# A change to a kernel

A Trainium2 kernel in Tile for eight cores. Each change is traced through the code before it is run; then its result is given, and at the end why.

## The inputs

From the reference program:

~~~python
kernel_name = 'mk_decoder_preln_d1_seqx_r4_d61a82'
~~~

The reference program's inputs, by name, type and shape, before any split over the cores:

~~~text
x: bfloat16 [8, 100, 256]
ctx_768: bfloat16 [8, 361, 192]
L0_attn_a_logit: bfloat16 [256]
L0_attn_W_dx: bfloat16 [272, 256]
L0_attn_b_dx: bfloat16 [256]
L0_attn_W_x: bfloat16 [272, 256]
L0_attn_b_x: bfloat16 [256]
L0_attn_W_gx: bfloat16 [256, 256]
L0_attn_b_gx: bfloat16 [256]
L0_attn_W_ga: bfloat16 [256, 256]
L0_attn_b_ga: bfloat16 [256]
L0_attn_W_o: bfloat16 [256, 256]
L0_attn_b_o: bfloat16 [256]
L0_xattn_Wq: bfloat16 [256, 256]
L0_xattn_bq: bfloat16 [256]
L0_xattn_Wk: bfloat16 [192, 256]
L0_xattn_bk: bfloat16 [256]
L0_xattn_Wv: bfloat16 [192, 256]
L0_xattn_bv: bfloat16 [256]
L0_xattn_Wo: bfloat16 [256, 256]
L0_xattn_bo: bfloat16 [256]
L0_ffn_Wg: bfloat16 [256, 8]
L0_ffn_bg: bfloat16 [8]
L0_ffn_W1: bfloat16 [8, 256, 1024]
L0_ffn_b1: bfloat16 [8, 1024]
L0_ffn_W2: bfloat16 [8, 1024, 256]
L0_ffn_b2: bfloat16 [8, 256]
~~~

## The kernel

This version passes the check below.

~~~python
import numpy as np
import ml_dtypes
import concourse.bass as bass
from concourse import mybir
AF = mybir.ActivationFunctionType
OP = mybir.AluOpType
AX = mybir.AxisListType
BF = mybir.dt.bfloat16
F32 = mybir.dt.float32
U32 = mybir.dt.uint32
T = 100
D = 256
KV = 361
DC = 192
ET = mybir.EngineType
H = 8
E = 8
F = 1024
CAP = 240
GROUPS = [list(range(8))]
def input_shard_spec():
    ax = ("core_a", "core_b", "hbm")
    return {"x": (ax, None, None), "ctx_768": (ax, None, None)}
def _consts():
    c = np.zeros((128, 456), np.float32)
    c[:, 0:128] = np.eye(128)
    for t in range(T):
        c[:t, 128 + t] = 1.0
    pos = np.arange(T)[:, None]
    div = np.exp(np.arange(0, 16, 2) * (-np.log(10000.0) / 16))
    pe = np.zeros((T, 16))
    pe[:, 0::2] = np.sin(pos * div)
    pe[:, 1::2] = np.cos(pos * div)
    c[0:16, 228:328] = pe.T / 100.0
    c[16:18, 228:328] = 1.0
    c[:, 328:456] = 1.0
    return c.astype(ml_dtypes.bfloat16)
def _rank_masks():
    m = np.zeros((8, 8, T), np.float32)
    for p in range(8):
        m[p, :p, :] = 1.0
    return m.astype(ml_dtypes.bfloat16)
def kernel(tc, ins, outs):
    nc = tc.nc
    out = outs[0]
    w = {k.replace("L0_", ""): v for k, v in ins.items()}
    cst_d = nc.inline_tensor(_consts(), name="cst_tab")
    msk_d = nc.inline_tensor(_rank_masks(), name="msk_tab")
    order = tc.manual_schedule(engines={ET.PE, ET.Activation, ET.DVE, ET.SP, ET.Pool})
    with tc.sbuf_pool(name="sb", bufs=1) as sb, tc.psum_pool(name="ps", bufs=1) as pp, order:
        def S(shape, dt=BF, name=None):
            return sb.tile(shape, dt, name=name)
        def P(bank, shape, dt=F32, name=None, off=0):
            return pp.tile(shape, dt, name=name, offset=bank * 2048 + off)
        def mm(o, l, r, start, stop, **kw):
            return nc.tensor.matmul(o, l, r, start=start, stop=stop, **kw)
        def col(v):
            return v[:].rearrange("(a p) -> p a", p=128)
        def row(v):
            return v[:].rearrange("(a n) -> a n", a=1)
        zt = S([128, 512], BF, "zt")
        nc.vector.memset(zt[:], 0.0)
        wxa = S([128, 256], BF, "wxa")
        nc.vector.memset(wxa[:], 0.0)
        wda = S([128, 256], BF, "wda")
        nc.vector.memset(wda[:], 0.0)
        brow = S([128, 776], BF, "brow")
        nc.vector.memset(brow[:], 0.0)
        vb1 = S([128, 128], BF, "vb1")
        nc.vector.memset(vb1[:], 0.0)
        b2 = S([128, D], BF, "b2")
        nc.vector.memset(b2[:], 0.0)
        eps = S([T, 1], F32, "eps")
        nc.vector.memset(eps[:], 1e-5)
        half = S([128, 1], F32, "half")
        nc.vector.memset(half[:], 0.5)
        nhalf = S([128, 1], F32, "nhalf")
        nc.vector.memset(nhalf[:], -0.5)
        quart = S([128, 1], F32, "quart")
        nc.vector.memset(quart[:], 0.25)
        x_sb = S([T, D], BF, "x_sb")
        nc.sync.dma_start(out=x_sb[:], in_=w["x"][0])
        al = S([128, 2], BF, "al")
        nc.scalar.dma_start(out=al[:], in_=col(w["attn_a_logit"]))
        cst = S([128, 456], BF, "cst")
        nc.scalar.dma_start(out=cst[:], in_=cst_d[:])
        ident = cst[:, 0:128]
        strict = cst[:T, 128:228]
        pet = cst[:, 228:328]
        ones = cst[:, 328:456]
        def load2(eng, name, rows, cols, p=128):
            t = S([p, rows // p, cols], BF, name + "_sb")
            eng.dma_start(out=t[:], in_=w[name][0:rows, :].rearrange("(a p) c -> p a c", p=p))
            return t
        W1 = [S([128, 2, F], BF, f"W1_{e}") for e in range(E)]
        W2 = [S([128, 8, D], BF, f"W2_{e}") for e in range(E)]
        paced = []
        def wload(o, i):
            d = nc.sync.dma_start(out=o, in_=i)
            if len(paced) >= 5:
                tc.add_manual_dep(d.ins, paced[-5].ins.name,
                                  mybir.DependencyInfo(mybir.DependencyClass.Sync, mybir.DependencyReason.DATA),
                                  reason="keep the DMA queues short")
            paced.append(d)
        def load_w1(e):
            for q in range(2):
                wload(W1[e][:, :, q * 512:(q + 1) * 512],
                      w["ffn_W1"][e][:, q * 512:(q + 1) * 512].rearrange("(a p) f -> p a f", p=128))
        def load_w2(e):
            for q in range(2):
                wload(W2[e][:, q * 4:(q + 1) * 4, :],
                      w["ffn_W2"][e][q * 512:(q + 1) * 512, :].rearrange("(a p) d -> p a d", p=128))
        Wx = load2(nc.sync, "attn_W_x", 256, 256)
        Wgx = load2(nc.sync, "attn_W_gx", 256, 256)
        Wga = load2(nc.sync, "attn_W_ga", 256, 256)
        nc.sync.dma_start(out=brow[0:1, 0:256], in_=row(w["attn_b_gx"]))
        nc.sync.dma_start(out=brow[0:1, 256:512], in_=row(w["attn_b_ga"]))
        Wk = load2(nc.sync, "xattn_Wk", 192, 256, 96)
        Wq = load2(nc.sync, "xattn_Wq", 256, 256)
        ctx = S([128, 3, DC], BF, "ctx")
        nc.sync.dma_start(out=ctx[:, 0:2, :], in_=w["ctx_768"][0, 0:256, :].rearrange("(a p) c -> p a c", p=128))
        nc.sync.dma_start(out=ctx[:105, 2, :], in_=w["ctx_768"][0, 256:361, :])
        Wdx = load2(nc.sync, "attn_W_dx", 256, 256)
        Wo_r = load2(nc.sync, "attn_W_o", 256, 256)
        load_w1(0)
        nc.sync.dma_start(out=vb1[0:64, :], in_=w["ffn_b1"][:, :].rearrange("e (a p) -> (e a) p", p=128))
        Wv = load2(nc.sync, "xattn_Wv", 192, 256, 96)
        Wg = load2(nc.sync, "ffn_Wg", 256, E)
        Wo = load2(nc.sync, "xattn_Wo", 256, 256)
        load_w2(0)
        nc.sync.dma_start(out=b2[0:E, :], in_=w["ffn_b2"][:, :])
        for e in range(1, E - 2):
            load_w1(e)
            load_w2(e)
        load_w1(E - 2)
        load_w1(E - 1)
        load_w2(E - 2)
        load_w2(E - 1)
        nc.gpsimd.dma_start(out=wxa[0:16, :], in_=w["attn_W_x"][256:272, :])
        nc.gpsimd.dma_start(out=wxa[16:17, :], in_=row(w["attn_b_x"]))
        wps = [P(7, [128, 512], F32, "warm_ps")]
        def warm(n, cols=512):
            for _ in range(n):
                mm(wps[-1][:, :cols], zt[:, :128], zt[:, :cols], True, True)
        def stats(src, nm):
            st = S([T, 6], F32, nm + "_st")
            nc.vector.bn_stats(st[:], src)
            mv = S([T, 2], F32, nm + "_mv")
            nc.vector.bn_aggr(mv[:], st[:])
            return mv
        def rstd_act(mv, nm):
            lv = S([T, 1], F32, nm + "_lv")
            nc.scalar.activation(lv[:], mv[:, 1:2], AF.Sqrt, bias=eps[:])
            rs = S([T, 1], F32, nm + "_rs")
            nc.vector.reciprocal(rs[:], lv[:])
            return rs
        def apply(src, mv, rs, nm):
            o = S([T, D], BF, nm)
            nc.vector.tensor_scalar(o[:], src, mv[:, 0:1], rs[:], OP.subtract, OP.mult)
            return o
        def transpose2(src, bank, nm):
            tp = P(bank, [128, 2, T], BF, nm + "_tp")
            for j in range(2):
                nc.tensor.transpose(tp[:, j, :], src[:, j * 128:(j + 1) * 128], ident[:T, :T])
            dst = S([128, 2, T], BF, nm + "_T")
            nc.vector.tensor_copy(dst[:], tp[:])
            return dst
        warm(8)
        mv1 = stats(x_sb[:], "ln1")
        rs1 = S([T, 1], F32, "ln1_rs")
        lv1 = S([T, 1], F32, "lv1")
        nc.gpsimd.tensor_scalar(lv1[:], mv1[:, 1:2], 1e-5, None, OP.add)
        nc.gpsimd.tensor_tensor(rs1[:], lv1[:], nhalf[:T, :], OP.pow)
        tha = S([128, 2], F32, "tha")
        nc.scalar.activation(tha[:], al[:], AF.Tanh, scale=0.5)
        aexph = S([128, 2], F32, "aexph")
        nc.vector.tensor_scalar(aexph[:], tha[:], 0.25, 0.25, OP.mult, OP.add)
        xn1 = apply(x_sb[:], mv1, rs1, "xn1")
        sx2 = S([128, 2], F32, "sx2")
        nc.vector.scalar_tensor_tensor(sx2[:], aexph[:], -4.0, aexph[:], OP.mult, OP.mult)
        nc.vector.tensor_scalar(sx2[:], sx2[:], 1.0, 0.0, OP.add, OP.max)
        sxh = S([128, 2], F32, "sxh")
        nc.gpsimd.tensor_tensor(sxh[:], sx2[:], half[:].to_broadcast([128, 2]), OP.pow)
        nc.gpsimd.dma_start(out=wda[0:16, :], in_=w["attn_W_dx"][256:272, :])
        nc.gpsimd.dma_start(out=wda[16:17, :], in_=row(w["attn_b_dx"]))
        nc.gpsimd.dma_start(out=wda[17:18, :], in_=row(w["attn_b_o"]))
        bqT = S([128, 2], BF, "bqT")
        nc.gpsimd.dma_start(out=bqT[:], in_=col(w["xattn_bq"]))
        bvT = S([128, 2], BF, "bvT")
        nc.gpsimd.dma_start(out=bvT[:], in_=col(w["xattn_bv"]))
        nc.gpsimd.dma_start(out=brow[0:1, 512:768], in_=row(w["xattn_bo"]))
        nc.gpsimd.dma_start(out=brow[0:1, 768:776], in_=row(w["ffn_bg"]))
        msk = S([128, T], BF, "msk")
        nc.gpsimd.memset(msk[:], 0.0)
        call = S([128, 16], BF, "call")
        nc.gpsimd.memset(call[:], 0.0)
        gsb = S([T, 128], BF, "gsb")
        nc.gpsimd.memset(gsb[:], 0.0)
        pid = nc.gpsimd.partition_id()
        spid = nc.sync.partition_id()
        nc.gpsimd.dma_start(out=msk[0:8, :], in_=msk_d[bass.ds(pid, 1), :, :].rearrange("a r t -> (a r) t"))
        identf = S([128, 128], F32, "identf")
        nc.gpsimd.tensor_copy(identf[:], ident)
        xT1 = transpose2(xn1, 1, "x1")
        xhp = P(2, [128, 2, T], F32, "xhp")
        for j in range(2):
            cs = slice(j * 128, (j + 1) * 128)
            mm(xhp[:, j, :], wxa[:, cs], pet, True, False)
            mm(xhp[:, j, :], Wx[:, 0, cs], xT1[:, 0, :], False, False)
            mm(xhp[:, j, :], Wx[:, 1, cs], xT1[:, 1, :], False, True)
        wkTp = P(6, [128, 2, DC], BF, "wkTp")
        for a in range(2):
            for b in range(2):
                nc.tensor.transpose(wkTp[:, b, a * 96:(a + 1) * 96], Wk[:, a, b * 128:(b + 1) * 128], ident[:96, :96])
        wkT = S([128, 2, DC], BF, "wkT")
        xh = S([128, 2, T], BF, "xh")
        nc.vector.tensor_tensor(xh[:], xhp[:], sxh[:].unsqueeze(2).to_broadcast([128, 2, T]), OP.mult)
        nc.vector.tensor_copy(wkT[:], wkTp[:])
        gp = P(3, [128, 4, T], F32, "gp")
        for g, Wt in enumerate((Wgx, Wga)):
            for j in range(2):
                o = gp[:, g * 2 + j, :]
                mm(o, brow[:, g * 256 + j * 128:g * 256 + (j + 1) * 128], ones[:, :T], True, False)
                mm(o, Wt[:, 0, j * 128:(j + 1) * 128], xh[:, 0, :], False, False)
                mm(o, Wt[:, 1, j * 128:(j + 1) * 128], xh[:, 1, :], False, True)
        wqTp = P(5, [128, 2, 256], BF, "wqTp")
        for a in range(2):
            for b in range(2):
                nc.tensor.transpose(wqTp[:, b, a * 128:(a + 1) * 128], Wq[:, a, b * 128:(b + 1) * 128], ident)
        wqT = S([128, 2, 256], BF, "wqT")
        nc.vector.tensor_copy(wqT[:], wqTp[:])
        Ap = P(0, [96, 2, 256], F32, "Ap")
        for a in range(2):
            for j in range(2):
                mm(Ap[:, a, :], wkT[:, j, a * 96:(a + 1) * 96], wqT[:, j, :], j == 0, j == 1)
        sc = float(1.0 / np.sqrt(32.0))
        Ahi = S([96, 2, 256], BF, "Ahi")
        Alo = S([96, 2, 256], BF, "Alo")
        th = S([128, 4, T], F32, "th")
        nc.scalar.activation(th[:], gp[:], AF.Tanh, scale=0.5)
        ag = S([128, 2, T], F32, "ag")
        nc.vector.scalar_tensor_tensor(ag[:], th[:, 2:4, :], 1.0, aexph[:].unsqueeze(2).to_broadcast([128, 2, T]), OP.add, OP.mult)
        a2 = S([128, 2, T], F32, "a2")
        nc.vector.tensor_tensor(a2[:], ag[:], ag[:], OP.mult)
        om = S([128, 2, T], F32, "om")
        nc.scalar.activation(om[:], a2[:], AF.Sqrt, bias=quart[:], scale=-0.25)
        xg = S([128, 2, T], F32, "xg")
        nc.vector.scalar_tensor_tensor(xg[:], th[:, 0:2, :], 1.0, xh[:], OP.add, OP.mult)
        nc.vector.tensor_scalar(Ahi[:], Ap[:], sc, None, OP.mult)
        rows = [128, 128, 105]
        cTp = P(6, [96, 2, 384], BF, "cTp")
        for a in range(2):
            for t in range(3):
                n = rows[t]
                nc.tensor.transpose(cTp[:, a, t * 128:t * 128 + n], ctx[:n, t, a * 96:(a + 1) * 96], ident[:n, :n])
        cT = S([96, 2, KV], BF, "cT")
        ap_ = P(4, [T, D], F32, "attn_ps")
        mm(ap_[:], xT1[:, 0, :], Wdx[:, 0, :], True, False)
        mm(ap_[:], xT1[:, 1, :], Wdx[:, 1, :], False, False)
        nc.vector.tensor_tensor(xg[:], om[:], xg[:], OP.mult)
        nc.scalar.copy(cT[:], cTp[:, :, 0:KV])
        wps.append(P(1, [128, 512], F32, "warm1"))
        warm(3)
        hs = S([128, 2, T], BF, "hs")
        for j in range(2):
            nc.vector.tensor_tensor_scan(hs[:, j, :], ag[:, j, :], xg[:, j, :], 0.0, OP.mult, OP.add)
        Mhi = S([128, 2, KV], BF, "Mhi")
        Mlo = S([128, 2, KV], BF, "Mlo")
        mps = [P(5 + j, [128, KV], F32, f"mp{j}") for j in range(2)]
        def m_part(A, first, last):
            for j in range(2):
                for a in range(2):
                    mm(mps[j][:], A[:, a, j * 128:(j + 1) * 128], cT[:, a, :], first and a == 0, last and a == 1)
        m_part(Ahi, True, False)
        nc.vector.scalar_tensor_tensor(Alo[:], Ap[:], sc, Ahi[:], OP.mult, OP.subtract)
        mm(ap_[:], pet, wda[:], False, False)
        mm(ap_[:], hs[:, 0, :], Wo_r[:, 0, :], False, False)
        mm(ap_[:], hs[:, 1, :], Wo_r[:, 1, :], False, True)
        up = P(2, [96, 2], F32, "up")
        for a in range(2):
            for j in range(2):
                mm(up[:, a:a + 1], wkT[:, j, a * 96:(a + 1) * 96], bqT[:, j:j + 1], j == 0, j == 1)
        u = S([96, 2], BF, "u")
        nc.scalar.mul(u[:], up[:], sc)
        m_part(Alo, False, True)
        wvTp = P(2, [128, 2, DC], BF, "wvTp")
        for a in range(2):
            for b in range(2):
                nc.tensor.transpose(wvTp[:, b, a * 96:(a + 1) * 96], Wv[:, a, b * 128:(b + 1) * 128], ident[:96, :96])
        sp = P(3, [T, KV], F32, "sp")
        for a in range(2):
            mm(sp[:], u[:, a:a + 1].to_broadcast([96, T]), cT[:, a, :], a == 0, False)
        b1p = P(0, [128, 128], BF, "b1p")
        nc.tensor.transpose(b1p[:], vb1[:], ident)
        rp = P(7, [128, 2, 8], F32, "rp")
        mm(rp[:, 0, :], ones, Wg[:, 0, :], True, False)
        mm(rp[:, 0, :], ones, Wg[:, 1, :], False, True)
        mm(rp[:T, 1, :], ones[:, :T], brow[:, 768:776], True, True)
        warm(2)
        x1 = S([T, D], F32, "x1")
        nc.vector.scalar_tensor_tensor(x1[:], ap_[:], 0.5, x_sb[:], OP.mult, OP.add)
        nc.scalar.copy(Mhi[:, 0, :], mps[0][:])
        nc.scalar.copy(Mhi[:, 1, :], mps[1][:])
        mv2 = stats(x1[:], "ln2")
        def mlo(j):
            nc.vector.tensor_tensor(Mlo[:, j, :], mps[j][:], Mhi[:, j, :], OP.subtract)
        lv2 = S([T, 1], F32, "lv2")
        nc.scalar.activation(lv2[:], mv2[:, 1:2], AF.Sqrt, bias=eps[:])
        wvT = S([128, 2, DC], BF, "wvT")
        nc.scalar.copy(wvT[:], wvTp[:])
        mlo(0)
        rs2 = S([T, 1], F32, "rs2")
        nc.vector.reciprocal(rs2[:], lv2[:])
        xn2 = apply(x1[:], mv2, rs2, "xn2")
        mlo(1)
        xT2 = transpose2(xn2, 1, "x2")
        Bp = P(2, [96, 2, 256], F32, "Bp")
        for a in range(2):
            for j in range(2):
                mm(Bp[:, a, :], wvT[:, j, a * 96:(a + 1) * 96], Wo[:, j, :], j == 0, j == 1)
        Bm = S([96, 2, 256], BF, "Bm")
        nc.vector.tensor_copy(Bm[:], Bp[:])
        for m in (Mhi, Mlo):
            for j in range(2):
                mm(sp[:], xT2[:, j, :], m[:, j, :], False, m is Mlo and j == 1)
        bop = P(4, [T, D], F32, "bop")
        mm(bop[:], ones[:, :T], brow[:, 512:768], True, False)
        for j in range(2):
            mm(bop[:], bvT[:, j:j + 1].to_broadcast([128, T]), Wo[:, j, :], False, j == 1)
        VW = S([128, 3, D], BF, "VW")
        vps = [P(5, [128, 2, D], F32, "vp01"), P(6, [128, D], F32, "vp2")]
        for t in range(3):
            n = rows[t]
            o = vps[0][:n, t, :] if t < 2 else vps[1][:n, :]
            for a in range(2):
                mm(o, cT[:, a, t * 128:t * 128 + n], Bm[:, a, :], a == 0, a == 1)
        wps.append(P(7, [128, 512], F32, "warm2"))
        warm(2)
        nmax = S([T, 1], F32, "nmax")
        nc.vector.tensor_reduce(nmax[:], sp[:], AX.X, OP.max, negate=True)
        pr = S([T, KV], BF, "pr")
        ssum = S([T, 1], F32, "ssum")
        nc.scalar.activation(pr[:], sp[:], AF.Exp, bias=nmax[:], accum_out=ssum[:])
        x1b = S([T, D], F32, "x1b")
        nc.vector.tensor_tensor(x1b[:], bop[:], x1[:], OP.add)
        nc.scalar.copy(VW[:, 0:2, :], vps[0][:])
        nc.scalar.copy(VW[:105, 2, :], vps[1][:105, :])
        b1 = S([128, 64], F32, "b1")
        nc.vector.tensor_copy(b1[:], b1p[:, 0:64])
        Wgc = S([128, 2, E], F32, "Wgc")
        nc.vector.scalar_tensor_tensor(Wgc[:], rp[:, 0:1, :].to_broadcast([128, 2, E]), -1.0 / D, Wg[:], OP.mult, OP.add)
        bgb = S([T, E], F32, "bgb")
        nc.vector.tensor_copy(bgb[:], rp[:T, 1, :])
        rsum = S([T, 1], F32, "rsum")
        nc.vector.reciprocal(rsum[:], ssum[:])
        pTp = P(1, [128, 3, T], BF, "pTp")
        pT = S([128, 3, T], BF, "pT")
        for t in range(3):
            n = rows[t]
            nc.tensor.transpose(pTp[:n, t, :], pr[:, t * 128:t * 128 + n], ident[:T, :T])
        nc.vector.tensor_copy(pT[:, 0:2, :], pTp[:, 0:2, :])
        nc.vector.tensor_copy(pT[:105, 2, :], pTp[:105, 2, :])
        warm(2)
        op_ = P(0, [T, D], F32, "xo_ps")
        for t in range(3):
            n = rows[t]
            mm(op_[:], pT[:n, t, :], VW[:n, t, :], t == 0, t == 2)
        warm(2)
        x2 = S([T, D], F32, "x2")
        nc.vector.scalar_tensor_tensor(x2[:], op_[:], rsum[:], x1b[:], OP.mult, OP.add)
        mv3 = stats(x2[:], "ln3")
        x2tp = P(3, [128, 2, T], F32, "x2tp")
        for j in range(2):
            nc.tensor.transpose(x2tp[:, j, :], x2[:, j * 128:(j + 1) * 128], identf[:T, :T])
        wps.append(P(7, [128, 512], F32, "warm3"))
        warm(4)
        rs3 = rstd_act(mv3, "ln3")
        x2T = S([128, 2, T], F32, "x2T")
        nc.scalar.copy(x2T[:], x2tp[:])
        xn3 = apply(x2[:], mv3, rs3, "xn3")
        xT3 = transpose2(xn3, 1, "x3")
        lp = P(0, [T, E], F32, "lp")
        for j in range(2):
            mm(lp[:], x2T[:, j, :], Wgc[:, j, :], j == 0, j == 1)
        lg = S([T, E], F32, "lg")
        nc.vector.scalar_tensor_tensor(lg[:], lp[:], rs3[:], bgb[:], OP.mult, OP.add)
        top = S([T, 8], F32, "top")
        nc.vector.max(top[:], lg[:])
        oh = S([T, 2, E], BF, "oh")
        for k in range(2):
            nc.vector.tensor_scalar(oh[:, k, :], lg[:], top[:, k:k + 1], None, OP.is_equal)
        ohf = oh[:].rearrange("t k e -> t (k e)")
        dl = S([T, 1], F32, "dl")
        nc.vector.tensor_tensor(dl[:], top[:, 0:1], top[:, 1:2], OP.subtract)
        hps, hhs = {}, {}
        def w1(e):
            hps[e] = [P(4 + 2 * (e % 2) + b, [128, 4, T], F32, f"hp{e}_{b}") for b in range(2)]
            for f in range(8):
                o = hps[e][f // 4][:, f % 4, :]
                for j in range(2):
                    mm(o, W1[e][:, j, f * 128:(f + 1) * 128], xT3[:, j, :], j == 0, j == 1)
        def gelu(e):
            hh = S([128, 8, T], BF, f"h{e}")
            hhs[e] = hh
            z = S([128, 4, T], F32, f"z{e}")
            nc.vector.tensor_tensor(z[:], hps[e][1][:], b1[:, e * 8 + 4:e * 8 + 8].unsqueeze(2).to_broadcast([128, 4, T]), OP.add)
            for f in range(4):
                nc.scalar.activation(hh[:, f, :], hps[e][0][:, f, :], AF.Gelu_apprx_tanh, bias=b1[:, e * 8 + f:e * 8 + f + 1])
            nc.scalar.activation(hh[:, 4:8, :], z[:], AF.Gelu_apprx_tanh)
        yps = {}
        def w2t(e):
            if e % 2 == 0:
                yps[e // 2] = P(1 + e // 2, [128, 2, 2, T], F32, f"yp{e}")
            for j in range(2):
                for f in range(8):
                    mm(yps[e // 2][:, e % 2, j, :], W2[e][:, f, j * 128:(j + 1) * 128], hhs[e][:, f, :], f == 0, f == 7)
        def w2n(e, y, lo, hi):
            for f in range(lo, hi):
                mm(y[:], hhs[e][:, f, :], W2[e][:, f, :], f == 0, f == 7)
        w1(0)
        gelu(0)
        cp = P(0, [128, 16], F32, "cp")
        mm(cp[:], ones[:T, :], ohf, True, True)
        cmine = S([1, 16], BF, "cmine")
        nc.vector.tensor_copy(cmine[:], cp[0:1, :])
        with tc.collective(replica_groups=GROUPS, shared_outs=[call[:]], sems=1) as cc:
            (recv,) = cc.sems
            inc = cc.remote_dma_broadcast_einops(call[0:8, :], cmine[:], remote_sem=recv, repeat="R p f -> S (R p) f")
            cc.wait_inc(recv, inc, acquire=[call[:]])
        w1(1)
        gelu(1)
        thg = S([T, 1], F32, "thg")
        nc.scalar.activation(thg[:], dl[:], AF.Tanh, scale=0.5)
        gv = S([T, 2], F32, "gv")
        nc.vector.tensor_scalar(gv[:, 0:1], thg[:], 0.5, 0.5, OP.mult, OP.add)
        nc.vector.tensor_scalar(gv[:, 1:2], thg[:], -0.5, 0.5, OP.mult, OP.add)
        ohg = S([T, 2, E], F32, "ohg")
        nc.vector.tensor_tensor(ohg[:], oh[:], gv[:].unsqueeze(2).to_broadcast([T, 2, E]), OP.mult)
        w2t(0)
        w1(2)
        gelu(2)
        w2t(1)
        w1(3)
        gelu(3)
        pos = P(0, [T, 2, E], F32, "pos")
        posf = pos[:].rearrange("t k e -> t (k e)")
        mm(posf, strict, ohf, True, False)
        mm(posf, msk[:], call[:], False, False)
        mm(pos[:, 1, :], ones[:, :T], call[:, 0:8], False, True)
        gk = S([T, 2, E], F32, "gk")
        nc.vector.scalar_tensor_tensor(gk[:], pos[:], float(CAP) - 0.5, ohg[:], OP.is_lt, OP.mult)
        gs = S([T, E], F32, "gs")
        nc.vector.tensor_tensor(gs[:], gk[:, 0, :], gk[:, 1, :], OP.add)
        nc.vector.tensor_copy(gsb[:, 0:E], gs[:])
        w2t(2)
        gB = S([128, E, T], F32, "gB")
        gbps = []
        def gate_copy(i):
            gbp, lo, hi = gbps[i]
            nc.vector.tensor_copy(gB[:, lo:hi, :], gbp[:, 0:hi - lo, :])
        def gate_rows(bank, lo, hi):
            gbp = P(bank, [128, 4, T], F32, f"gbp{lo}")
            for e in range(lo, hi):
                mm(gbp[:, e - lo, :], gsb[:, e:e + 1].to_broadcast([T, 128]), ident[:T, :T], True, True)
            gbps.append((gbp, lo, hi))
        accT = S([128, 2, T], F32, "accT")
        def yacc(q):
            t = S([128, 2, 2, T], F32, f"yt{q}")
            g = gB[:, 2 * q:2 * q + 2, :].unsqueeze(2).to_broadcast([128, 2, 2, T])
            nc.vector.tensor_tensor(t[:], yps[q][:], g, OP.mult)
            nc.gpsimd.tensor_tensor(accT[:], t[:, 0, :, :] if q == 0 else accT[:], t[:, 1 if q == 0 else 0, :, :], OP.add)
            if q:
                nc.gpsimd.tensor_tensor(accT[:], accT[:], t[:, 1, :, :], OP.add)
        gate_rows(0, 0, 4)
        gate_rows(3, 4, 6)
        gTp = gbps[1][0][:, 2, :]
        mm(gTp, gsb[:], ident[:T, :T], True, True)
        gT = S([128, T], BF, "gT")
        w1(4)
        gate_copy(0)
        gate_copy(1)
        nc.vector.tensor_copy(gT[:], gTp)
        gelu(4)
        yacc(0)
        w2t(3)
        w1(5)
        gelu(5)
        yacc(1)
        w2t(4)
        w1(6)
        gelu(6)
        acc = S([T, D], F32, "acc")
        bp = P(0, [T, D], F32, "bp")
        mm(bp[:], gT[:], b2[:], True, True)
        nc.vector.tensor_tensor(acc[:], bp[:], x2[:], OP.add)
        w2t(5)
        yacc(2)
        w1(7)
        gelu(7)
        y6 = P(1, [T, D], F32, "y6")
        w2n(6, y6, 0, 8)
        acc6 = S([T, D], F32, "acc6")
        nc.vector.scalar_tensor_tensor(acc6[:], y6[:], gs[:, 6:7], acc[:], OP.mult, OP.add)
        y7 = P(2, [T, D], F32, "y7")
        w2n(7, y7, 0, 4)
        acp = P(0, [T, 2, 128], F32, "acp")
        for j in range(2):
            nc.tensor.transpose(acp[:, j, :], accT[:, j, :], identf[:])
        w2n(7, y7, 4, 8)
        accb = S([T, D], F32, "accb")
        nc.vector.tensor_tensor(accb[:], acp[:].rearrange("t a c -> t (a c)"), acc6[:], OP.add)
        fin = S([T, D], BF, "fin")
        nc.vector.scalar_tensor_tensor(fin[:], y7[:], gs[:, 7:8], accb[:], OP.mult, OP.add)
        every = S([T, 8, D], BF, "every")
        with tc.collective(replica_groups=GROUPS, shared_outs=[every[:]], sems=1) as cc:
            (recv,) = cc.sems
            inc = cc.remote_dma_broadcast_einops(every[:], fin[:], remote_sem=recv, repeat="R p f -> S p R f")
            cc.wait_inc(recv, inc, acquire=[every[:]])
        with tc.If(spid == 0):
            nc.sync.dma_start(out=out[:, :, :].rearrange("b t d -> t b d"), in_=every[:])
~~~

## The check

Each version is built for the chip and then run in the instruction-level simulator with its race detector on. The run must end, and the outputs must be finite and agree with the reference within bounds. A version can fail by a data race, a semaphore race, a deadlock, NaN or inf, wrong values, a read of memory that it has not written, or a refusal by the build. The simulator fills memory that was never written with NaN and refuses most reads of bytes that still belong to an earlier tile. Tile gives a tile its slot at its first write; tiles of one tag take their slots in the order in which the code first writes them, while other ready work may be reordered; a deadlock over slots is found when the kernel is built.

## Change 1, to the kernel above

~~~diff
--- before.py
+++ after.py
@@ -334,25 +334,15 @@
             o = vps[0][:n, t, :] if t < 2 else vps[1][:n, :]
             for a in range(2):
                 mm(o, cT[:, a, t * 128:t * 128 + n], Bm[:, a, :], a == 0, a == 1)
-        wps.append(P(7, [128, 512], F32, "warm2"))
-        warm(2)
+        wps.append(P(2, [128, 512], F32, "warm2"))
+        warm(1, 256)
         nmax = S([T, 1], F32, "nmax")
         nc.vector.tensor_reduce(nmax[:], sp[:], AX.X, OP.max, negate=True)
         pr = S([T, KV], BF, "pr")
         ssum = S([T, 1], F32, "ssum")
         nc.scalar.activation(pr[:], sp[:], AF.Exp, bias=nmax[:], accum_out=ssum[:])
-        x1b = S([T, D], F32, "x1b")
-        nc.vector.tensor_tensor(x1b[:], bop[:], x1[:], OP.add)
-        nc.scalar.copy(VW[:, 0:2, :], vps[0][:])
+        nc.vector.tensor_copy(VW[:, 0:2, :], vps[0][:])
         nc.scalar.copy(VW[:105, 2, :], vps[1][:105, :])
-        b1 = S([128, 64], F32, "b1")
-        nc.vector.tensor_copy(b1[:], b1p[:, 0:64])
-        Wgc = S([128, 2, E], F32, "Wgc")
-        nc.vector.scalar_tensor_tensor(Wgc[:], rp[:, 0:1, :].to_broadcast([128, 2, E]), -1.0 / D, Wg[:], OP.mult, OP.add)
-        bgb = S([T, E], F32, "bgb")
-        nc.vector.tensor_copy(bgb[:], rp[:T, 1, :])
-        rsum = S([T, 1], F32, "rsum")
-        nc.vector.reciprocal(rsum[:], ssum[:])
         pTp = P(1, [128, 3, T], BF, "pTp")
         pT = S([128, 3, T], BF, "pT")
         for t in range(3):
@@ -360,8 +350,12 @@
             nc.tensor.transpose(pTp[:n, t, :], pr[:, t * 128:t * 128 + n], ident[:T, :T])
         nc.vector.tensor_copy(pT[:, 0:2, :], pTp[:, 0:2, :])
         nc.vector.tensor_copy(pT[:105, 2, :], pTp[:105, 2, :])
-        warm(2)
-        op_ = P(0, [T, D], F32, "xo_ps")
+        rsum = S([T, 1], F32, "rsum")
+        nc.vector.reciprocal(rsum[:], ssum[:])
+        x1b = S([T, D], F32, "x1b")
+        nc.vector.tensor_tensor(x1b[:], bop[:], x1[:], OP.add)
+        warm(1, 256)
+        op_ = P(5, [T, D], F32, "xo_ps")
         for t in range(3):
             n = rows[t]
             mm(op_[:], pT[:n, t, :], VW[:n, t, :], t == 0, t == 2)
@@ -369,6 +363,12 @@
         x2 = S([T, D], F32, "x2")
         nc.vector.scalar_tensor_tensor(x2[:], op_[:], rsum[:], x1b[:], OP.mult, OP.add)
         mv3 = stats(x2[:], "ln3")
+        b1 = S([128, 64], F32, "b1")
+        nc.vector.tensor_copy(b1[:], b1p[:, 0:64])
+        Wgc = S([128, 2, E], F32, "Wgc")
+        nc.vector.scalar_tensor_tensor(Wgc[:], rp[:, 0:1, :].to_broadcast([128, 2, E]), -1.0 / D, Wg[:], OP.mult, OP.add)
+        bgb = S([T, E], F32, "bgb")
+        nc.vector.tensor_copy(bgb[:], rp[:T, 1, :])
         x2tp = P(3, [128, 2, T], F32, "x2tp")
         for j in range(2):
             nc.tensor.transpose(x2tp[:, j, :], x2[:, j * 128:(j + 1) * 128], identf[:T, :T])
~~~

### Trace

1. Hunks in order.
   - (a) Tile "warm2" moves from bank 7 to bank 2, and `warm(2)` becomes `warm(1, 256)`.
   - (b) The blocks for x1b, b1, Wgc, bgb and rsum leave their place before the pT work. The copy of `VW[:, 0:2, :]` goes from ScalarE to VectorE.
   - (c) rsum and x1b come back after the pT copies. The next `warm(2)` becomes `warm(1, 256)`. `op_` moves from bank 0 to bank 5.
   - (d) b1, Wgc and bgb come back after `mv3 = stats(...)`, before x2tp. No SBUF shape changes, and no explicit semaphore or collective is touched.

2. Bank 2, "warm2". Its users in code order are xhp, up, wvTp, Bp, then the new tile. Is Bp still wanted when the filler matmul lands? Its only reader is `nc.vector.tensor_copy(Bm[:], Bp[:])`. That stands earlier in VectorE's order than nmax, and the vps matmuls on TensorE consume Bm before the filler. The slot comes free from work already behind it. [128, 512] F32 is 2048 bytes, exactly one bank.

3. "warm2" is written at columns 0:256, again at 0:256 after the pT transposes, then at 0:512 by the unchanged `warm(2)` after the op_ loop. Each uses start and stop True from the zeroed zt, and nothing reads it. The next owner of bank 2 is yp2, `P(1 + e // 2, ...)` with e=2, written long after on the same engine. No reader exists to see partial columns.

4. Bank 7. rp is written by three matmuls and read by Wgc and bgb, which now come later. The next tile there is "warm3", whose `wps.append(P(7, ...))` and `warm(4)` follow x2tp in the code. Does TensorE now wait on something that waits on TensorE? The VectorE chain is x2, bn_stats, bn_aggr, b1, Wgc, bgb. After x2, none of these needs TensorE output later than rp and b1p, so `warm(4)` is released. The reads also precede the new tile's first write in code, so rp's data survives. In rp, the second group's start clears bits over the zero region but not data, as the Trainium skill's PSUM page says, so the finished first sum remains.

5. Bank 0. The users are Ap, b1p, formerly op_, and now lp directly. b1p is read at `nc.vector.tensor_copy(b1[:], b1p[:, 0:64])`, moved behind stats. The first lp matmul follows xT3's transposes, and xT3 depends on xn3, which comes after b1 on VectorE. The b1 copy is done before lp can start. No overwrite is possible, and no cycle arises.

6. Bank 5. The users are mp0, vp01, op_, then hp0_1 (4 + 0 + 1). The op_ loop reads `VW[:n, t, :]`, and VW slices 0 and 1 come from the VectorE copy of vps[0], so vp01's reader must finish first regardless of the slot. op_ [100, 256] F32 takes 1 KiB of the bank, t=0 starts, t=2 stops. x2 reads it; w1(0) needs xT3, which derives from x2. hp0_1 therefore comes after that read.

7. Engine cycle around VW and pT. VectorE: nmax, VW copy (needs the t=0,1 vps matmuls), pT copies, rsum, x1b, x2. TensorE: vps, filler, pT transposes, filler, op_, filler. ScalarE: Exp (needs nmax), the VW 105-row copy, later lv3. The transposes need pr, which needs nmax and no later VectorE item. The pT copies need the transposes, which need no VectorE item behind them. rsum needs ssum from Exp. The three orders contain no loop.

8. Legality of the moved copy. VectorE reads F32 PSUM [128, 512] and writes BF to SBUF; one PSUM input is allowed. Partitions: vp01 has n=128 for t=0 and t=1, so all 128 rows were written. The ScalarE copy reads bank 6, a different bank from VectorE's bank 5, so no conflict arises there. The last row group stays at 105 rows on both sides.

9. Names before use. rsum and x1b both precede x2 in code. bop in bank 4 is read by x1b, and its next owner hp0_0 comes after x2. Wgc precedes the lp matmul, bgb precedes lg, and b1 precedes `gelu(0)`. The arithmetic expressions are unchanged, so values stay the same.

10. Bank 3: sp is read by nmax and Exp. x2tp follows x2, which depends on both through pr and ssum. The tail was not altered.

11. Weighing: every rehoused tile has a predecessor whose last reader stands ahead of it on an engine that does not wait on the new writer. The riskiest access is the late read of rp in bank 7 beside "warm3"; it closes because Wgc and bgb now stand before `wps.append(P(7, [128, 512], F32, "warm3"))` and depend on no later TensorE work. The forecast is that the version passes.

Verdict before the run: it passes the check (chance of passing: 95 in 100).

### Result

The version passed the check.

## Why change 1 passed

A near version deadlocked:

~~~text
concourse.bass_interp.DeadlockException: Deadlock detected!
Tile warm2_420 (needed by I-421, InstMatmult from kernel.py::56) is waiting for a slot of tag 'offset=14336 bytes=2048 bufs=1 align_bytes=32' of pool 'ps' (bufs=1); all of that tag's slots are held by rp_367.
If the tiles on a line above must be live at the same time, raise bufs= for their tag or give some of them another tag.
If tiles on the same bytes must be live at the same time, give one of them other bytes, for example with offset= or a larger ring window.
Core 0, ins I-431, InstMatmult from kernel.py::350 deadlocked waiting for instruction I-421, InstMatmult from kernel.py::56 to start in instruction I-431
[cut]
~~~

From that version to this one:

~~~diff
--- before.py
+++ after.py
@@ -335,5 +335,5 @@
             for a in range(2):
                 mm(o, cT[:, a, t * 128:t * 128 + n], Bm[:, a, :], a == 0, a == 1)
-        wps.append(P(7, [128, 512], F32, "warm2"))
+        wps.append(P(2, [128, 512], F32, "warm2"))
         warm(1, 256)
         nmax = S([T, 1], F32, "nmax")
@@ -356,5 +356,5 @@
         nc.vector.tensor_tensor(x1b[:], bop[:], x1[:], OP.add)
         warm(1, 256)
-        op_ = P(0, [T, D], F32, "xo_ps")
+        op_ = P(5, [T, D], F32, "xo_ps")
         for t in range(3):
             n = rows[t]
~~~

The place most easily broken is the reuse of the banks holding rp (bank 7) and b1p (bank 0), because Wgc, bgb and b1, their readers on VectorE, now stand behind `mv3 = stats(x2[:], "ln3")`.

The near version kept `P(7, [128, 512], F32, "warm2")`. Its message says warm2 waits for offset 14336, which is 7 × 2048, held by rp. VectorE runs in the written order, so Wgc and bgb come after x2. x2 needs op_, op_ needs pT, and the pT transposes stand on TensorE behind the filler matmul that needs warm2. That is a circle; the message's second instruction, I-431, waits for I-421, the filler.

Bank 0 held the same kind of circle: `P(0, [T, D], F32, "xo_ps")` would wait for the b1 copy, which stands behind x2, which reads op_. The printed message does not name it, and no run of it alone is shown.

Here warm2 takes bank 2, whose last reader is the Bm copy ahead of nmax. op_ takes bank 5, whose reader, the VW copy, stands ahead of the pT copies. The next takers, warm3 and lp, come after x2 and wait on nothing circular.

The deciding rule comes from the message: a tile waits until its slot's holder is released.

On a chip. No chip run of this version is shown, and a pass in the simulator leaves that open.

The trace in hindsight. Step 4 decided it, with steps 2, 5 and 6: each new owner's predecessor is read by something that needs no later TensorE work. Step 6 is false in "The users are mp0, vp01, op_, then hp0_1": bank 5 also held wqTp, from `P(5, [128, 2, 256], BF, "wqTp")`, before mp0. Its reader, the wqT copy, precedes mp0's first write, so the conclusion stands. The other numbers recount: op_ is 1024 bytes, yp2 lies in bank 2, hp0_1 in bank 5. The pass settles the doubts over a cycle at warm3 and lp. Step 11 is too wide in "on an engine that does not wait on the new writer": VectorE does wait on op_, at x2. What holds is that the VW copy, the last reader of vp01, stands ahead of that wait. The trace did not state what the old banks would have caused. No step rested on a guess.

To carry over. When readers of a PSUM tile are moved later on an in-order engine, check every next tile in that tile's bank: its first write must not be needed, through any engine, by work standing ahead of those readers.
